# A change to a kernel

A Trainium2 kernel in raw Bass for eight cores. Each change is traced through the code before it is run; then its result is given, and at the end why.

## The inputs

From the reference program:

~~~python
kernel_name = 'mk_prb_d2_jaxref_r8_879a21'
~~~

The reference program's inputs, by name, type and shape, before any split over the cores:

~~~text
L0_attn_inputs: float32 [4, 512, 512]
L0_attn_conv_w: float32 [3, 512, 384]
L0_attn_conv_b: float32 [384]
L0_attn_wq: float32 [128, 16, 64]
L0_attn_bq: float32 [16, 64]
L0_attn_wk: float32 [128, 16, 64]
L0_attn_bk: float32 [16, 64]
L0_attn_wv: float32 [128, 16, 64]
L0_attn_bv: float32 [16, 64]
L0_attn_wo: float32 [16, 64, 128]
L0_attn_bo: float32 [128]
L0_attn_proj_w: float32 [128, 512]
L0_attn_proj_b: float32 [512]
L0_ffn_W_base: float32 [512, 512]
L0_ffn_b_base: float32 [512]
L0_ffn_W_router: float32 [8, 512]
L0_ffn_A_stack: float32 [8, 16, 512]
L0_ffn_B_stack: float32 [8, 512, 16]
L1_attn_wq: float32 [512, 512]
L1_attn_bq: float32 [512]
L1_attn_wk: float32 [512, 512]
L1_attn_bk: float32 [512]
L1_attn_wv: float32 [512, 512]
L1_attn_bv: float32 [512]
L1_attn_wl: float32 [512, 512]
L1_attn_bl: float32 [512]
L1_ffn_qweight_gu: uint32 [64, 2752]
L1_ffn_qzeros_gu: uint32 [4, 344]
L1_ffn_scales_gu: float32 [4, 2752]
L1_ffn_g_idx_gu: int32 [512]
L1_ffn_qweight_down: uint32 [172, 512]
L1_ffn_qzeros_down: uint32 [10, 64]
L1_ffn_scales_down: float32 [10, 512]
L1_ffn_g_idx_down: int32 [1376]
~~~

## The kernel

This version passes the check below. Parts that the changes do not touch are left out, as marked.

~~~python
import math
from contextlib import ExitStack
import concourse.bass as bass
from concourse import mybir
F32 = mybir.dt.float32
BF16 = mybir.dt.bfloat16
U32 = mybir.dt.uint32
U16 = mybir.dt.uint16
U8 = mybir.dt.uint8
I32 = mybir.dt.int32
ALU = mybir.AluOpType
ACT = mybir.ActivationFunctionType
AX_X = mybir.AxisListType.X
P = 128
CORES = 8
BATCH, SEQ, D = 4, 512, 512
L = BATCH * SEQ // CORES
HALVES = SEQ // L
NT = L // P
KD = D // P
EPS = 1e-5
TAPS = 3
LC = L + TAPS - 1
NTC = -(-LC // P)
W = 128
H0, DH0 = 16, 64
HG = 4
NHG = H0 // HG
NBLK = L // P
STEPS = NHG * NBLK
NPAIR = H0 * DH0 // P
NE, RANK = 8, 16
ER = NE * RANK
AR = ER + NE
LORA_SCALE = 32.0 / RANK
N_CONV = TAPS * KD * 3 * W
CONV_LOAD = 3 * 3 * W
N_CONV_LOADS = N_CONV // CONV_LOAD
R_WQ = 0
R_WK = R_WQ + H0 * DH0
R_WV = R_WK + H0 * DH0
R_AR = R_WV + H0 * DH0
R_BASE = R_AR + KD * AR
R_WO = R_BASE + KD * D
R_PROJ = R_WO + NPAIR * W
R_B = R_PROJ + D
N_REST = R_B + D
REST_LOADS = [(R_WQ, R_WK), (R_WK, R_WV), (R_WV, R_AR), (R_AR, R_BASE), (R_BASE, R_WO), (R_WO, R_PROJ), (R_PROJ, N_REST)]
H1, DH1 = 32, 16
N_W1 = 3 * KD * D
STAGE = 92 * 1024
KEYS_AT = 32768 + 4096 + 4096 + 16384
QPARTS = (0, 0, 0, 1, 1, 2)
KPARTS = (0, 1, 2, 0, 1, 0)
KS = len(QPARTS) * DH1
HPT = P // DH1
NQ = D // P
NQK = 2 * NQ
TPG = 4
NG = P // TPG
NCH = NT
HB = NG // 2
OB = 4
OA = NG // OB
INTER = 1376
FT = -(-INTER // P)
NPACK = 8
G_GU, G_D = D // P, INTER // P
GU_COLS = 2 * FT * P
GU_ROW = GU_COLS + GU_COLS // NPACK
D_ROW = D + D // NPACK
N_INDEX = KD + FT
C_SHIFT, C_LOW, C_ONES, N_CONTROL = N_INDEX, N_INDEX + 1, N_INDEX + 2, N_INDEX + 3
B_CONV, B_Q, B_K, B_V, B_O, B_Q1, B_K1 = 0, 3, 11, 19, 27, 28, 32
N_BF = 36
def spread(ap, n):
    return ap.unsqueeze(2).broadcast_to([ap.shape[0], ap.shape[1], n])
def by_place(ap):
    return ap.rearrange("p (c q g) -> p c q g", q=TPG, g=NG)
def by_token(ap):
    return ap.rearrange("p (c g q) -> p c q g", q=TPG, g=NG)
def carrier_of(nc, ctx, name):
    s = ctx.enter_context(nc.semaphore(name))
    return lambda eng: eng.sem_inc(s, 1)
SIZE = {F32: 4, BF16: 2, U32: 4, I32: 4}
SBUF_FIRST = 16512
class Sbuf:
    def __init__(self, nc):
        self.nc, self.next = nc, SBUF_FIRST
    def __call__(self, name, shape, dt, offset):
        return self.nc.alloc_sbuf_tensor_at(name, shape, dt, offset=offset)
    def bytes_of(self, shape, dt):
        return -(-math.prod(shape[1:]) * SIZE[dt] // 32) * 32
    def small(self, name, shape, dt=F32):
        t = self(name, shape, dt, self.next)
        self.next += self.bytes_of(shape, dt)
        return t
    def room(self, size):
        first = self.next
        self.next += size
        return first
    def row(self, offset, shapes):
        made = []
        for name, shape, dt in shapes:
            made.append(self(name, shape, dt, offset))
            offset += self.bytes_of(shape, dt)
        return made
def layer0(nc, ctx, at, ps, x, w_conv_in, w_rest_in, bias_f, proj_b, base_b, ident, ident_bf, causal, iota8,
           w1_in, gu_packed_in, d_packed_in, gu_table, d_table, index_in, keep):
    x1, idf, w_conv, xin, w1, gu, idx, w1_loaded, w, dpk, sh, bf = (keep[n] for n in "x1 idf w_conv xin w1 gu idx w1_loaded w_rest dpk sh bf".split())
    def sem(name):
        return ctx.enter_context(nc.semaphore(name))
    sb = at.small
    pk, zt = at.row(at.stage + KEYS_AT, (("pk", [P, KD, GU_COLS // 4], U32), ("zt", [P, 2, GU_COLS // 4], U32)))
# ... lines 115 to 125 left out
    sums = sb("sums", [P, 3, HG])
# ... lines 127 to 141 left out
    MM, SC, PT, AV = 0, 2, 6, 7
    BASE = SC
    CONV = (MM, MM + 1, PT)
    XT = SC
    carry = carrier_of(nc, ctx, "carrier")
    const_in, brow_in, ident_in, index_loaded = (sem(n) for n in "const_in brow_in ident_in index_loaded".split())
    conv_in = [sem(f"conv_in{n}") for n in range(N_CONV_LOADS)]
    rest_in = [sem(f"rest_in{n}") for n in range(len(REST_LOADS))]
    x_in = [sem(f"x_in{t}") for t in range(NTC)]
    res_in, packed_in = sem("res_in"), [sem(f"packed_in{k}") for k in range(KD)]
    gu_in = [sem(f"gu_in{k}") for k in range(KD)]
    zeroed, mhalf_set, brow_ready = sem("zeroed"), sem("mhalf_set"), sem("brow_ready")
    index_chain, index_ready, gu_nib, gu_z_turned, gu_z_split, gu_sum = (
        sem(n) for n in "index_chain index_ready gu_nib gu_z_turned gu_z_split gu_sum".split())
    gu_made, base_read = keep["gu_made"], sem("base_read")
    st_done, ve_ready, rstd_ready, xn_ready = sem("st_done"), sem("ve_ready"), sem("rstd_ready"), sem("xn_ready")
    xt_done, xT_act, xT_dve = sem("xt_done"), sem("xT_act"), sem("xT_dve")
# ... lines 159 to 162 left out
    sc_full, mx_ready, nmx_ready, exp_done = sem("sc_full"), sem("mx_ready"), sem("nmx_ready"), sem("exp_done")
    rsum_ready, prob_ready, tr_full, probT_ready = sem("rsum_ready"), sem("prob_ready"), sem("tr_full"), sem("probT_ready")
    av_done, o_ready, wo_done = sem("av_done"), sem("o_ready"), sem("wo_done")
    hT_full, hT_ready, a_ready = sem("hT_full"), sem("hT_ready"), sem("a_ready")
    res_ready, base_full, x1_ready, st1_done = sem("res_ready"), keep["base_full"], sem("x1_ready"), keep["st1_done"]
    N_CONST = 4
    S_ROUTER = (1, 2, 3, 4, 5, 6)
    R_STEPS = 13
    I_STEPS = 4
    EARLY, S_NIBBLES = 2, 2
    S_PREPARED = {3: 2}
    S_SCALED = {4: (2, 0), 5: (2, 1)}
    GATHER_AFTER = {2: 3, 3: 4}
    S_RESIDUAL = 4
    D_FIRST = 4 * R_AR // (4 * D_ROW)
    D_SECOND = 4 * R_WO // (4 * D_ROW)
    AHEAD = 2
    gi, shift_gu, low, ones = sh[:, 0:N_INDEX], *(sh[:, n:n + 1].bitcast(U32) for n in (C_SHIFT, C_LOW, C_ONES))
    def gu_turned(dve, k):
        z = gu[:, k, GU_COLS:GU_ROW].bitcast(U32)
        dve.wait_ge(gu_in[k], 16)
        dve.tensor_scalar(z, z, ones, None, ALU.bitwise_xor).then_inc(gu_z_turned, 1)
    def gu_split(dve, k):
        zv = gu[:, k, GU_COLS:GU_ROW].bitcast(U32).rearrange("p (b n) -> p b n", b=2 * FT)
        halves = zt[:, k % 2, :].rearrange("p (b h n) -> p b h n", b=2 * FT, h=2)
        dve.wait_ge(gu_z_turned, k + 1)
        if k >= 2:
            dve.wait_ge(gu_sum, k - 1)
        dve.tensor_scalar(halves[:, :, 0, :], zv, low, None, ALU.bitwise_and).then_inc(gu_z_split, 1)
        dve.tensor_scalar(halves[:, :, 1, :], zv, 4, low, ALU.logical_shift_right, ALU.bitwise_and).then_inc(gu_z_split, 1)
    def gu_summed(dve, k):
        dve.wait_ge(gu_nib, k + 1)
        dve.wait_ge(gu_z_split, 2 * k + 2)
        v = pk[:, k, :].bitcast(U16)
        dve.tensor_tensor(v, v, zt[:, k % 2, :].bitcast(U16), ALU.add).then_inc(gu_sum, 1)
    def gu_scaled(dve, k, half):
        c = slice(half * GU_COLS // 2, (half + 1) * GU_COLS // 2)
        dve.wait_ge(gu_sum, k + 1)
        v = gu[:, k, c]
        dve.scalar_tensor_tensor(v, pk[:, k, :].bitcast(U8)[:, c], 16.0, v, ALU.subtract, ALU.mult).then_inc(gu_made, 1)
    keep["gu_steps"] = (gu_turned, gu_split, gu_summed, gu_scaled)
    def mm_bank(use, hg=0):
        n = {"q": 3 * hg + (hg > 0), "k": 3 * hg + 1 + (hg > 0), "v": 3 * hg + 2 + (hg > 0), "ar": 3, "hT": 3 * NHG + 1, "wo": 3 * NHG + 2}[use]
        return MM + n % 2
    def score(s, h):
        return ps[:, SC + s % 2 * 2 + h % 2, h // 2 * P:(h // 2 + 1) * P]
    def tile_rows(t):
        return min(P, LC - t * P)
    def on_sync(sp):
        def packed(k):
            sp.dma_start(pk[:, k, :], gu_packed_in[:, k * GU_COLS // 4:(k + 1) * GU_COLS // 4]).then_inc(packed_in[k], 16)
        sp.dma_start(sh[:], index_in).then_inc(index_loaded, 16)
        for t in range(NTC):
            sp.dma_start(xin[0:tile_rows(t), t, :], x[t * P:t * P + tile_rows(t), :]).then_inc(x_in[t], 16)
        sp.dma_start(idf[:], ident).then_inc(ident_in, 16)
        sp.dma_start(w_conv[:, 0:CONV_LOAD], w_conv_in[:, 0:CONV_LOAD]).then_inc(conv_in[0], 16)
        for n in range(1, N_CONV_LOADS):
            c = slice(n * CONV_LOAD, (n + 1) * CONV_LOAD)
            sp.dma_start(w_conv[:, c], w_conv_in[:, c]).then_inc(conv_in[n], 16)
            if n <= EARLY:
                packed(n - 1)
        sp.dma_start(bf[:], bias_f).then_inc(const_in, 16)
        sp.dma_start(idb[:], ident_bf).then_inc(const_in, 16)
        sp.dma_start(neg[:], causal).then_inc(const_in, 16)
        sp.dma_start(io8[:], iota8).then_inc(const_in, 16)
        def rest(n):
            c = slice(*REST_LOADS[n])
            sp.dma_start(w[:, c], w_rest_in[:, c]).then_inc(rest_in[n], 16)
        for n in range(3):
            rest(n)
        rest(3)
        rest(4)
        rest(5)
        rest(6)
        for k in range(EARLY, KD):
            packed(k)
        sp.wait_ge(conv_full, 3)
        for n in range(3):
            c = slice(n * KD * D, (n + 1) * KD * D)
            sp.dma_start(w1[:, c], w1_in[:, c]).then_inc(w1_loaded[n], 16)
        sp.dma_start(x1[:], x[1:1 + L, :].rearrange("(t p) d -> p t d", p=P)).then_inc(res_in, 16)
        sp.dma_start(brow[:], bass.AP(proj_b.tensor, 0, [[0, P], [1, D]])).then_inc(brow_in, 16)
        sp.dma_start(brow2[:], bass.AP(base_b.tensor, 0, [[0, P], [1, D]])).then_inc(brow_in, 16)
        sp.dma_start(dpk[:].rearrange("p n c -> p (n c)"), d_packed_in).then_inc(keep["dpk_in"], 16)
    def on_pool(pool):
        def gather(k):
            pool.indirect_dma_start(gu[:, k, :], None, gu_table, bass.IndirectOffsetOnAxis(idx[:, k:k + 1], 0)).then_inc(gu_in[k], 16)
        pool.memset(mv[:], 0.0).then_inc(zeroed, 1)
        pool.memset(mhalf[:], -0.5).then_inc(mhalf_set, 1)
        pool.wait_ge(mhalf_set, 1)
        pool.wait_ge(ve_ready, 1)
        pool.tensor_tensor(rstd[:], veps[:], mhalf[:], ALU.pow).then_inc(rstd_ready, 1)
        pool.wait_ge(index_ready, 1)
        for k in range(KD):
            if k in GATHER_AFTER:
                pool.wait_ge(rest_in[GATHER_AFTER[k]], 16)
            gather(k)
        for s in range(STEPS):
            pool.wait_ge(rsum_ready, s + 1)
            pv = prob[:, s % 3, :].rearrange("p (h k) -> p h k", h=HG)
            pool.tensor_tensor(pv, pv, spread(rsum[:, s % 3, :], P), ALU.mult).then_inc(prob_ready, 1)
            if s == S_RESIDUAL:
                pool.wait_ge(brow_in, 32)
                pool.tensor_tensor(brow[:], brow[:], brow2[:], ALU.add).then_inc(brow_ready, 1)
                pool.wait_ge(brow_ready, 1)
# ... lines 268 to 272 left out
        for n in range(D_FIRST):
            pool.indirect_dma_start(keep["d"][:, n, :], None, d_table, bass.IndirectOffsetOnAxis(idx[:, KD + n:KD + n + 1], 0)).then_inc(keep["d_in"][n], 16)
        pool.wait_ge(base_read, 1)
        for n in range(D_FIRST, D_SECOND):
            pool.indirect_dma_start(keep["d"][:, n, :], None, d_table, bass.IndirectOffsetOnAxis(idx[:, KD + n:KD + n + 1], 0)).then_inc(keep["d_in"][n], 16)
    def on_act(act):
        def bias(col, r=slice(0, P)):
            return bf[r, col:col + 1]
        def queries(hg):
            act.wait_ge(q_full, hg + 1)
            for hp in range(2):
                act.activation(qh[:, 2 * hg + hp, :], ps[:, mm_bank("q", hg), hp * L:(hp + 1) * L], ACT.Identity,
                               bias=bias(B_Q + 2 * hg + hp)).then_inc(q_ready, 1)
        def exps(s):
            act.wait_ge(nmx_ready, s + 1)
            if s >= 3:
                act.wait_ge(tr_full, s - 2)
            for h in range(HG):
                e = act.activation(prob[:, s % 3, h * P:(h + 1) * P], score(s, h), ACT.Exp,
                                   bias=nmx[:, s % 3, h % 2, h // 2:h // 2 + 1], scale=DH0 ** -0.5, accum_out=sums[:, s % 3, h:h + 1])
            e.then_inc(exp_done, 1)
        def outputs(hg):
            act.wait_ge(av_done, NBLK * (hg + 1))
            for hp in range(2):
                act.activation(o[:, 2 * hg + hp, :], ps[:, AV, hp * L:(hp + 1) * L], ACT.Identity,
                               bias=bias(B_V + 2 * hg + hp)).then_inc(o_ready, 1)
# ... lines 299 to 324 left out
    def on_dve(dve):
# ... lines 326 to 340 left out
        def indices():
            def step(n, ins):
                ins.then_inc(index_chain, 1)
                dve.wait_ge(index_chain, n)
            dve.wait_ge(index_loaded, 16)
            step(1, dve.tensor_copy(gf[:], gi))
            parts = ((slice(0, KD), G_GU), (slice(KD, KD + FT), G_D))
            for c, g in parts:
                e = dve.tensor_scalar(gn[:, c], gf[:, c], 0.0, float(g), ALU.is_lt, ALU.mult)
            step(2, e)
            step(3, dve.tensor_tensor(gf[:], gf[:], gn[:], ALU.add))
            for c, g in parts:
                e = dve.tensor_scalar(gf[:, c], gf[:, c], 0.0, float(g - 1), ALU.max, ALU.min)
            step(I_STEPS, e)
            dve.tensor_copy(idx[:], gf[:]).then_inc(index_ready, 1)
        def gu_nibbles(k):
            dve.wait_ge(packed_in[k], 16)
            dve.tensor_scalar(pk[:, k, :], pk[:, k, :], shift_gu, low, ALU.logical_shift_right, ALU.bitwise_and).then_inc(gu_nib, 1)
        def keys(hg):
            dve.wait_ge(k_full, hg + 1)
            dve.tensor_tensor(kh[:, 2 * hg:2 * hg + 2, :], ps[:, mm_bank("k", hg), :].rearrange("p (n t) -> p n t", n=2),
                              spread(bf[:, B_K + 2 * hg:B_K + 2 * hg + 2], L), ALU.add).then_inc(k_ready, 1)
        def values(hg):
            dve.wait_ge(v_full, hg + 1)
            n = HG * DH0
            dve.tensor_copy(vh[:, :, hg * n:(hg + 1) * n], ps[:, mm_bank("v", hg), :].rearrange("p (b n) -> p b n", b=NBLK)).then_inc(v_ready, 1)
        def chain(n, ins):
            ins.then_inc(router_chain, 1)
            dve.wait_ge(router_chain, n)
        def router_shift():
            dve.wait_ge(har_ready, 1)
            chain(1, dve.tensor_reduce(rmx[:], har[:, :, ER:AR], AX_X, ALU.max))
            chain(2, dve.tensor_tensor(rp[:], har[:, :, ER:AR], spread(rmx[:], NE), ALU.subtract))
        def router_probs():
            dve.wait_ge(router_exp, 1)
            chain(3, dve.tensor_reduce(rs[:], rp[:], AX_X, ALU.add))
            chain(4, dve.reciprocal(rs[:], rs[:]))
            chain(5, dve.tensor_tensor(rp[:], rp[:], spread(rs[:], NE), ALU.mult))
        def router_top():
            carry(dve)
            for t in range(NT):
                top_i = dve.max(top[:, t, :], rp[:, t, :])
            chain(6, top_i)
            carry(dve)
            for t in range(NT):
                idx_i = dve.max_index(topi[:, t, :], top[:, t, :], rp[:, t, :])
            chain(7, idx_i)
        def router_share():
            dve.tensor_tensor(rs[:], top[:, :, 0], top[:, :, 1], ALU.add)
            chain(8, dve.tensor_copy(topf[:], topi[:]))
            chain(9, dve.reciprocal(rs[:], rs[:]))
            chain(10, dve.tensor_tensor(wsel[:], top[:, :, 0:2], spread(rs[:], 2), ALU.mult))
        def router_combine():
            iov = io8[:].rearrange("p (t e) -> p t e", t=NT)
            for j in range(2):
                e = dve.tensor_tensor(eq[:, j, :, :], iov, spread(topf[:, :, j], NE), ALU.is_equal)
            chain(11, e)
            for j in range(2):
                e = dve.tensor_tensor(eq[:, j, :, :], eq[:, j, :, :], spread(wsel[:, :, j], NE), ALU.mult)
            chain(12, e)
            chain(R_STEPS, dve.tensor_tensor(comb[:], eq[:, 0, :, :], eq[:, 1, :, :], ALU.add))
        def router_weigh():
            for t in range(NT):
                hv = har[:, t, 0:ER].rearrange("p (e r) -> p e r", e=NE)
                dve.scalar_tensor_tensor(hv, hv, LORA_SCALE, spread(comb[:, t, :], RANK), ALU.mult, ALU.mult).then_inc(comb_ready, 1)
        ROUTER = (router_shift, router_probs, router_top, router_share, router_combine, router_weigh)
        def maxes(s):
            dve.wait_ge(sc_full, s + 1)
            v = ps[:, SC + s % 2 * 2:SC + s % 2 * 2 + 2, 0:2 * P].rearrange("p e (n k) -> p e n k", n=HG // 2)
            dve.tensor_reduce(mx[:, s % 3], v, AX_X, ALU.max).then_inc(mx_ready, 1)
            dve.wait_ge(mx_ready, s + 1)
            if s >= 3:
                dve.wait_ge(exp_done, s - 2)
            dve.tensor_scalar(nmx[:, s % 3], mx[:, s % 3], -DH0 ** -0.5, None, ALU.mult).then_inc(nmx_ready, 1)
        def recips(s):
            dve.wait_ge(exp_done, s + 1)
            if s >= 3:
                dve.wait_ge(prob_ready, s - 2)
            dve.reciprocal(rsum[:, s % 3, :], sums[:, s % 3, :]).then_inc(rsum_ready, 1)
        def probT_copy(s):
            dve.wait_ge(tr_full, s + 1)
            if s >= 2:
                dve.wait_ge(av_done, s - 1)
            dve.tensor_copy(probT[:, s % 2, :], ps[:, PT, :]).then_inc(probT_ready, 1)
        indices()
        norm()
        for k in range(1, KD, 2):
            dve.wait_ge(xt_done, k + 1)
            dve.tensor_copy(xT[:, k, :], ps[:, XT + k, 0:LC]).then_inc(xT_dve, 1)
        for k in range(EARLY):
            gu_nibbles(k)
            gu_turned(dve, k)
            gu_split(dve, k)
            gu_summed(dve, k)
            for half in range(2):
                gu_scaled(dve, k, half)
        dve.wait_ge(const_in, 16 * N_CONST)
        for hg in range(AHEAD):
            keys(hg)
            values(hg)
        for s in range(STEPS + 3):
# ... lines 442 to 444 left out
                keys(s // NBLK + AHEAD)
            if 1 <= s <= STEPS:
                recips(s - 1)
            if 2 <= s < STEPS + 2:
                probT_copy(s - 2)
            if s % NBLK == 1 and s // NBLK + AHEAD < NHG:
                values(s // NBLK + AHEAD)
            if s in S_ROUTER:
                ROUTER[S_ROUTER.index(s)]()
            if s == S_NIBBLES:
                for k in range(EARLY, KD):
                    gu_nibbles(k)
            if s in S_PREPARED:
                gu_turned(dve, S_PREPARED[s])
                gu_split(dve, S_PREPARED[s])
                gu_summed(dve, S_PREPARED[s])
            if s in S_SCALED:
                gu_scaled(dve, *S_SCALED[s])
        for t in range(NT):
            dve.wait_ge(base_full, t + 1)
            dve.wait_ge(res_ready, NT)
            dve.tensor_tensor(x1[:, t, :], ps[:, BASE + t, :], x1[:, t, :], ALU.add).then_inc(x1_ready, 1)
            dve.wait_ge(x1_ready, t + 1)
            dve.bn_stats(keep["stats1"][:, t, :], x1[:, t, :]).then_inc(st1_done, 1)
            dve.wait_ge(st1_done, 2 * t + 1)
            carry(dve)
            dve.bn_aggr(keep["mv1"][:, t, :], keep["stats1"][:, t, :]).then_inc(st1_done, 1)
            dve.wait_ge(st1_done, 2 * t + 2)
            dve.tensor_scalar(keep["veps1"][:, t:t + 1], keep["mv1"][:, t, 1:2], EPS, None, ALU.add).then_inc(keep["ve1_ready"], 1)
    def on_pe(pe):
        def transposes_in():
            pe.wait_ge(xn_ready, NTC)
            for k in range(KD):
                for t in range(NTC):
                    r = tile_rows(t)
                    last = pe.transpose(ps[:, XT + k, t * P:t * P + r], xin[0:r, t, k * P:(k + 1) * P], idf[0:r, 0:r])
                last.then_inc(xt_done, 1)
        def convolution():
            for j in range(TAPS):
                for k in range(KD):
# ... lines 485 to 488 left out
                    if c % CONV_LOAD == 0:
                        pe.wait_ge(conv_in[c // CONV_LOAD], 16)
                    first, end = j + k == 0, j == TAPS - 1 and k == KD - 1
                    for m in range(3):
# ... lines 493 to 495 left out
        def project_q(hg):
            if hg == 0:
                pe.wait_ge(conv_ready, 1)
                pe.wait_ge(rest_in[0], 16)
            elif hg == 1:
                pe.wait_ge(v_ready, 1)
            else:
                pe.wait_ge(k_ready, hg)
            for hp in range(2):
                c = R_WQ + (2 * hg + hp) * P
                last = pe.matmul(ps[:, mm_bank("q", hg), hp * L:(hp + 1) * L], w[:, c:c + P], conv[:, 0, :], start=True, stop=True)
            last.then_inc(q_full, 1)
        def project_k(hg):
            if hg == 0:
                pe.wait_ge(conv_ready, 2)
                pe.wait_ge(rest_in[1], 16)
            elif hg == 1:
                pe.wait_ge(har_ready, 1)
            else:
                pe.wait_ge(v_ready, hg)
            for hp in range(2):
                c = R_WK + (2 * hg + hp) * P
                last = pe.matmul(ps[:, mm_bank("k", hg), hp * L:(hp + 1) * L], w[:, c:c + P], conv[:, 1, :], start=True, stop=True)
            last.then_inc(k_full, 1)
        def project_v(hg):
            pe.wait_ge(q_ready, 2 * hg + 2)
            if hg == 0:
                pe.wait_ge(conv_ready, 3)
                pe.wait_ge(rest_in[2], 16)
            n = HG * DH0
            for b in range(NBLK):
                last = pe.matmul(ps[:, mm_bank("v", hg), b * n:(b + 1) * n], conv[:, 2, b * P:(b + 1) * P],
                                 w[:, R_WV + hg * n:R_WV + (hg + 1) * n], start=True, stop=True)
            last.then_inc(v_full, 1)
        def tokens(t):
            return slice(1 + t * P, 1 + (t + 1) * P)
        def project_ar():
            pe.wait_ge(k_ready, 1)
            pe.wait_ge(rest_in[3], 16)
            for t in range(NT):
                for k in range(KD):
                    last = pe.matmul(ps[:, mm_bank("ar"), t * AR:(t + 1) * AR], xT[:, k, tokens(t)], w[:, R_AR + k * AR:R_AR + (k + 1) * AR],
                                     start=(k == 0), stop=(k == KD - 1))
            last.then_inc(ar_full, 1)
        def base(t):
            pe.wait_ge(exp_done, STEPS - 1)
            pe.wait_ge(rest_in[4], 16)
            for k in range(KD):
                last = pe.matmul(ps[:, BASE + t, :], xT[:, k, tokens(t)], w[:, R_BASE + k * D:R_BASE + (k + 1) * D], start=(k == 0), stop=False, skip_group_check=True)
            if t == NT - 1:
                last.then_inc(base_read, 1)
# ... lines 547 to 559 left out
        def transposes(s):
            pe.wait_ge(prob_ready, s + 1)
            if s >= 1:
                pe.wait_ge(probT_ready, s)
            for h in range(HG):
                last = pe.transpose(ps[:, PT, h * P:(h + 1) * P], prob[:, s % 3, h * P:(h + 1) * P], idf[:])
            last.then_inc(tr_full, 1)
        def weighted(s):
            hg, b = s // NBLK, s % NBLK
            pe.wait_ge(probT_ready, s + 1)
            if b == 0:
                pe.wait_ge(v_ready, hg + 1)
                if hg > 0:
                    pe.wait_ge(o_ready, 2 * hg)
            for h in range(HG):
                r, c = DH0 * (h % 2), h // 2 * L + b * P
                last = pe.matmul(ps[r:r + DH0, AV, c:c + P], vh[:, b, (hg * HG + h) * DH0:(hg * HG + h + 1) * DH0],
                                 probT[:, s % 2, h * P:(h + 1) * P], start=True, stop=True, skip_group_check=True)
            last.then_inc(av_done, 1)
        def out_proj(hg):
            pe.wait_ge(o_ready, 2 * hg + 2)
            if hg == 0:
                pe.wait_ge(v_ready, NHG)
                pe.wait_ge(rest_in[5], 16)
            for hp in range(2):
                n = 2 * hg + hp
                last = pe.matmul(ps[:, mm_bank("wo"), 0:L], w[:, R_WO + n * W:R_WO + (n + 1) * W], o[:, n, :], start=(n == 0), stop=(n == NPAIR - 1), skip_group_check=True)
            if hg == NHG - 1:
                last.then_inc(wo_done, 1)
        def adapters_turned():
            pe.wait_ge(comb_ready, NT)
            pe.wait_ge(k_ready, NHG)
            for t in range(NT):
                last = pe.transpose(ps[:, mm_bank("hT"), t * P:(t + 1) * P], har[:, t, 0:ER], idf[:])
            last.then_inc(hT_full, 1)
# ... lines 595 to 626 left out
        pe.wait_ge(hT_ready, 1)
        pe.wait_ge(rest_in[6], 16)
        for t in range(NT):
            pe.matmul(ps[:, BASE + t, :], hT[:, t * P:(t + 1) * P], w[:, R_B:R_B + D], start=False, stop=False, skip_group_check=True)
# ... lines 631 to 636 left out
def layer1(nc, ctx, at, ps, bias_f, bv1, d_table, qk_dram, out, keep):
    x1, idf, w1, gu, d, idx, mv, w1_loaded, dpk, sh, bf = (keep[n] for n in "x1 idf w1 gu d idx mv1 w1_loaded dpk sh bf".split())
    def sem(name):
        return ctx.enter_context(nc.semaphore(name))
    sb = at.small
    NH = 4
    third = 4 * KD * D
    yf, vT = at.row(at.w1, (("yf", [P, NCH, D], F32), ("vT", [P, NCH, D], F32)))
    S, = at.row(at.w1 + third, (("S", [P, NCH, NG, H1], F32),))
# ... lines 646 to 659 left out
    MM, ACC, SC, OUT = 0, 2, 4, 6
    TR, XT = SC, SC
# ... lines 662 to 671 left out
    def v_view(c):
        return vT[:, c, :].rearrange("p (d g) -> p g d", g=NG)
    def gu_tile(m, k, up):
        c = (2 * m + up) * P
        return gu[:, k, c:c + P]
    shift, low, ones = (sh[:, n:n + 1].bitcast(U32) for n in (C_SHIFT, C_LOW, C_ONES))
    M_SCORES, M_WEIGHTED, M_TURNED = (3, 4), (7, 8), (8, 9)
    LAG = 3
    D_SECOND = 4 * R_WO // (4 * D_ROW)
# ... lines 681 to 696 left out
    def on_pool(pool):
        def gather(n):
            pool.indirect_dma_start(d[:, n, :], None, d_table, bass.IndirectOffsetOnAxis(idx[:, KD + n:KD + n + 1], 0)).then_inc(d_in[n], 16)
        def last_qk(u):
            pool.wait_ge(s_["mid_ready"], u + 1)
            pool.tensor_tensor(qk3[:, u, 2, :], rf[:, u % 2, :], qk3[:, u, 1, :], ALU.subtract).then_inc(s_["lo_ready"], 1)
        def v_rest(c):
            pool.wait_ge(s_["vh_ready"], c + 1)
            pool.tensor_tensor(v_view(c), v_view(c), vp3[:, c, :, 0, :], ALU.subtract).then_inc(s_["vr_ready"], 1)
        def v_last(c):
            pool.wait_ge(s_["vm_ready"], c + 1)
            pool.tensor_tensor(vp3[:, c, :, 2, :], v_view(c), vp3[:, c, :, 1, :], ALU.subtract).then_inc(s_["vl_ready"], 1)
        def normalise(c):
            pool.wait_ge(s_["rs_ready"], c + 1)
            pool.tensor_tensor(S[:, c, :, :], S[:, c, :, :], spread(rs[:, c, :], H1), ALU.mult).then_inc(s_["p_ready"], 1)
        def last_part(c):
            pool.wait_ge(s_["pm_ready"], c + 1)
            pool.tensor_tensor(pp[:, c, 2, :], T[:, c, :], pp[:, c, 1, :], ALU.subtract).then_inc(s_["pl_ready"], 1)
        def context(c):
            pool.wait_ge(s_["ct_ready"], c + 1)
            v = x1[:, c, :].rearrange("p (h d) -> p h d", d=DH1)
            pool.tensor_tensor(v, v, ct[:, 0, :, :].rearrange("p d h -> p h d"), ALU.add).then_inc(s_["x1c_ready"], 1)
        pool.memset(mhalf[:], -0.5).then_inc(s_["mhalf_set1"], 1)
        pool.wait_ge(s_["mhalf_set1"], 1)
        for t in range(NT):
            pool.wait_ge(keep["ve1_ready"], t + 1)
            pool.tensor_tensor(rstd[:, t:t + 1], veps[:, t:t + 1], mhalf[:, t:t + 1], ALU.pow).then_inc(s_["rstd_ready1"], 1)
        pool.wait_ge(keep["base_full"], NT)
        for n in range(D_SECOND, FT):
            gather(n)
        for u in range(NQK):
            last_qk(u)
            g = slice(u % NQ * (NG // NQ), (u % NQ + 1) * (NG // NQ))
            pool.memset(vb[:, u // NQ, g].rearrange("p g n q w d -> p (g n q w d)").bitcast(U32), 0).then_inc(s_["zeroed1"], 1)
        for c in range(NCH):
            v_rest(c)
            v_last(c)
        after = {3: (normalise, 0), 4: (normalise, 1), 5: (last_part, 0), 6: (last_part, 1), 9: (context, 0), 10: (context, 1)}
        for f, c in ((normalise, 0), (normalise, 1), (last_part, 0), (last_part, 1), (context, 0), (context, 1)):
            f(c)
    def on_act(act):
        def qk_parts(u):
            act.wait_ge(s_["qk_full"], u + 1)
            act.activation(qk3[:, u, 0, :], ps[:, MM + u % 2, 0:L], ACT.Identity, bias=bf[:, B_Q1 + u:B_Q1 + u + 1]).then_inc(s_["hi_ready"], 1)
            act.wait_ge(s_["r_ready"], u + 1)
            act.activation(qk3[:, u, 1, :], rf[:, u % 2, :], ACT.Copy).then_inc(s_["mid_ready"], 1)
        def v_first(c):
            act.wait_ge(s_["vT_ready"], c + 1)
            act.activation(vp3[:, c, :, 0, :], v_view(c), ACT.Copy).then_inc(s_["vh_ready"], 1)
        def v_mid(c):
            act.wait_ge(s_["vr_ready"], c + 1)
            act.activation(vp3[:, c, :, 1, :], v_view(c), ACT.Copy).then_inc(s_["vm_ready"], 1)
        def place_l(c):
            act.wait_ge(s_["vl_ready"], c + 1)
            act.wait_ge(s_["zeroed1"], NQK)
            for q in range(TPG):
                r = slice(32 * q, 32 * q + 32)
                last = act.activation(vb[r, c, :, 1, q, 0, :], vp3[r, c, :, 2, :], ACT.Copy)
            last.then_inc(s_["v_l_placed"], 1)
        def exps(c):
            act.wait_ge(s_["sub_ready"], 2 * c + 2)
            v = S[:, c, :, :].rearrange("p g t -> p (g t)")
            act.activation(v, v, ACT.Exp, scale=DH1 ** -0.5).then_inc(s_["exp_ready"], 1)
        def prob_hi(c):
            act.wait_ge(s_["T_ready"], c + 1)
            act.wait_ge(s_["sc_full1"], NCH)
            act.activation(pp[:, c, 0, :], T[:, c, :], ACT.Copy).then_inc(s_["ph_ready"], 1)
        def prob_mid(c):
            act.wait_ge(s_["T_rest"], c + 1)
            act.activation(pp[:, c, 1, :], T[:, c, :], ACT.Copy).then_inc(s_["pm_ready"], 1)
        def o_copy(c):
            act.wait_ge(s_["av_done1"], c + 1)
            if c > 0:
                act.wait_ge(s_["otr_full"], c)
            for hf in range(2):
                act.activation(osb[:, :, 2 * hf:2 * hf + 2, :].rearrange("p a b h -> p b a h"),
                               ps[:, OUT + hf, :].rearrange("p (b a h) -> p b a h", b=2, h=H1), ACT.Copy).then_inc(s_["o_ready1"], 1)
        def gate_tanh(m):
            act.wait_ge(s_["gu_full"], m + 1)
            if m >= 2:
                act.wait_ge(s_["gs_done"], m - 1)
            act.activation(th[:, m % 2, :], ps[:, MM + m % 2, 0:L], ACT.Tanh, scale=0.5).then_inc(s_["th_done"], 1)
        for k in range(0, KD, 2):
            act.wait_ge(s_["xt_done1"], k + 1)
            act.activation(by_place(xT[:, k, :]), by_token(ps[:, XT + k, 0:L]), ACT.Copy).then_inc(s_["xT_act1"], 1)
        for u in range(NQK):
            qk_parts(u)
        for c in range(NCH):
            v_first(c)
            v_mid(c)
        gate_tanh(0)
        for c in range(NCH):
            place_l(c)
        at = {3: ((exps, 0),), 4: ((exps, 1),), 5: ((prob_hi, 0), (prob_mid, 0)), 6: ((prob_hi, 1), (prob_mid, 1)), 7: ((o_copy, 0),), 8: ((o_copy, 1),)}
        for m in range(FT):
            if m > 0:
                gate_tanh(m)
            for f, c in at.get(m, ()):
                f(c)
    def on_dve(dve):
        def norm():
            for t in range(NT):
                dve.wait_ge(s_["rstd_ready1"], t + 1)
                dve.tensor_scalar(xn[:, t, :].rearrange("p (b r) -> p b r", b=NPACK), x1[:, t, :].rearrange("p (r b) -> p b r", b=NPACK),
                                  mv[:, t, 0:1], rstd[:, t:t + 1], ALU.subtract, ALU.mult).then_inc(s_["xn_ready1"], 1)
        def rest(u):
            dve.wait_ge(s_["hi_ready"], u + 1)
            if u >= 2:
                dve.wait_ge(s_["lo_ready"], u - 1)
            dve.scalar_tensor_tensor(rf[:, u % 2, :], ps[:, MM + u % 2, 0:L], bf[:, B_Q1 + u:B_Q1 + u + 1], qk3[:, u, 0, :], ALU.add, ALU.subtract).then_inc(s_["r_ready"], 1)
        def value_rows(c):
            dve.wait_ge(const_in, 16)
            dve.wait_ge(s_["v_full1"], c + 1)
            dve.tensor_tensor(yf[:, c, :], ps[:, MM + c % 2, :], bvb[:], ALU.add).then_inc(s_["y_ready"], 1)
            dve.wait_ge(s_["y_ready"], c + 1)
            dve.transpose(vT[:, c, :], yf[:, c, :]).then_inc(s_["vT_ready"], 1)
        def place_hm(c):
            dve.wait_ge(s_["vm_ready"], c + 1)
            dve.wait_ge(s_["zeroed1"], NQK)
            for q in range(TPG):
                r = slice(32 * q, 32 * q + 32)
                last = dve.tensor_copy(vb[r, c, :, 0, q, :, :], vp3[r, c, :, 0:2, :])
            last.then_inc(s_["v_hm_placed"], 1)
        def max_sub(c):
            dve.wait_ge(s_["sc_full1"], c + 1)
            for hf in range(2):
                g = slice(hf * HB, (hf + 1) * HB)
                v = ps[:, SC + hf, :].rearrange("p (g t) -> p g t", t=H1)
                dve.tensor_reduce(mx[:, c, g], v, AX_X, ALU.max).then_inc(s_["mx_ready1"], 1)
            for hf in range(2):
                g = slice(hf * HB, (hf + 1) * HB)
                v = ps[:, SC + hf, :].rearrange("p (g t) -> p g t", t=H1)
                dve.wait_ge(s_["mx_ready1"], 2 * c + 2)
                dve.tensor_tensor(S[:, c, g, :], v, spread(mx[:, c, g], H1), ALU.subtract).then_inc(s_["sub_ready"], 1)
        def sums(c):
            dve.wait_ge(s_["exp_ready"], c + 1)
            dve.tensor_reduce(sm[:, c, :], S[:, c, :, :], AX_X, ALU.add).then_inc(s_["sum_ready"], 1)
            dve.wait_ge(s_["sum_ready"], c + 1)
            dve.reciprocal(rs[:, c, :], sm[:, c, :]).then_inc(s_["rs_ready"], 1)
        def turn(c):
            dve.wait_ge(s_["p_ready"], c + 1)
            dve.transpose(T[:, c, :], S[:, c, :, :].rearrange("p g t -> p (g t)")).then_inc(s_["T_ready"], 1)
        def prob_rest(c):
            dve.wait_ge(s_["ph_ready"], c + 1)
            dve.tensor_tensor(T[:, c, :], T[:, c, :], pp[:, c, 0, :], ALU.subtract).then_inc(s_["T_rest"], 1)
        def fold(c):
            dve.wait_ge(s_["otr_full"], c + 1)
            if c > 0:
                dve.wait_ge(s_["ct_ready"], c)
            for hf in range(2):
                v = ps[:, TR + hf, :].rearrange("p (n w d) -> p n d w", w=2, d=DH1)
                dve.tensor_reduce(cx[:, hf * HB:(hf + 1) * HB, :], v, AX_X, ALU.add).then_inc(s_["cx_ready"], 1)
            dve.wait_ge(s_["cx_ready"], 2 * c + 2)
            if c > 0:
                dve.wait_ge(s_["x1c_ready"], c)
            dve.transpose(ct[:, 0, :, :].rearrange("p d h -> p (d h)"), cx[:].rearrange("p n d -> p d n")).then_inc(s_["ct_ready"], 1)
        def d_nibbles():
            dve.wait_ge(keep["dpk_in"], 16)
            v = dpk[:].rearrange("p n c -> p (n c)")
            dve.tensor_scalar(v, v, shift, low, ALU.logical_shift_right, ALU.bitwise_and).then_inc(s_["d_nib"], 1)
        def d_prepared():
            for n in range(FT):
                dve.wait_ge(d_in[n], 16)
            z, half = d[:, :, D:D_ROW].bitcast(U32), D // NPACK
            dve.tensor_scalar(z, z, ones, None, ALU.bitwise_xor).then_inc(s_["d_z_turned"], 1)
            dve.wait_ge(s_["d_z_turned"], 1)
            dve.wait_ge(s_["lo_ready"], NQK)
            dve.tensor_scalar(dzt[:, :, 0:half], z, low, None, ALU.bitwise_and).then_inc(s_["d_z_split"], 1)
            dve.tensor_scalar(dzt[:, :, half:2 * half], z, 4, low, ALU.logical_shift_right, ALU.bitwise_and).then_inc(s_["d_z_split"], 1)
            dve.wait_ge(s_["d_nib"], 1)
            dve.wait_ge(s_["d_z_split"], 2)
            v = dpk[:].rearrange("p n c -> p (n c)").bitcast(U16)
            dve.tensor_tensor(v, v, dzt[:].rearrange("p n c -> p (n c)").bitcast(U16), ALU.add).then_inc(s_["d_sum"], 1)
        def d_scaled(n):
            dve.wait_ge(s_["d_sum"], 1)
            v = d[:, n, 0:D]
            dve.scalar_tensor_tensor(v, dpk[:, n, :].bitcast(U8), 16.0, v, ALU.subtract, ALU.mult).then_inc(s_["d_made"], 1)
        def gated(m):
            b = m % 2
            dve.wait_ge(s_["th_done"], m + 1)
            dve.scalar_tensor_tensor(gs[:, b, :], th[:, b, :], 1.0, ps[:, MM + b, 0:L], ALU.add, ALU.mult).then_inc(s_["gs_done"], 1)
            dve.wait_ge(s_["gs_done"], m + 1)
            if m >= NH:
                dve.wait_ge(s_["down_done"], m - NH + 1)
            dve.tensor_tensor(by_token(h[:, m % NH, :]), by_place(gs[:, b, :]), by_place(ps[:, MM + b, L:2 * L]), ALU.mult).then_inc(s_["h_ready"], 1)
        norm()
        for k in range(1, KD, 2):
            dve.wait_ge(s_["xt_done1"], k + 1)
            dve.tensor_copy(by_place(xT[:, k, :]), by_token(ps[:, XT + k, 0:L])).then_inc(s_["xT_dve1"], 1)
        d_nibbles()
        turned, split, summed, scaled = keep["gu_steps"]
        k = KD - 1
        between = {1: ((turned, (k,)), (split, (k,))), 2: ((summed, (k,)),), 3: ((scaled, (k, 0)),), 5: ((scaled, (k, 1)),)}
        for u in range(NQK):
            rest(u)
            for f, a in between.get(u, ()):
                f(dve, *a)
        for c in range(NCH):
            value_rows(c)
        d_prepared()
        gated(0)
        for c in range(NCH):
            place_hm(c)
        d_scaled(0)
        before = {3: ((max_sub, 0),), 4: ((sums, 0), (max_sub, 1)), 5: ((turn, 0), (sums, 1), (prob_rest, 0)), 6: ((turn, 1), (prob_rest, 1))}
        after = {8: ((fold, 0),), 9: ((fold, 1),)}
        for m in range(FT):
            if m > 0:
                gated(m)
            for f, c in before.get(m, ()):
                f(c)
            if m + 1 < FT:
                d_scaled(m + 1)
            for f, c in after.get(m, ()):
                f(c)
        for t in range(NT):
            dve.wait_ge(s_["down_done"], FT + t)
            dve.wait_ge(s_["x1c_ready"], NCH)
            v = x1[:, t, :].rearrange("p (i b) -> p b i", b=2)
            dve.scalar_tensor_tensor(v, ps[:, ACC + t, :].rearrange("p (b i) -> p b i", b=2), 0.5, v, ALU.mult, ALU.add).then_inc(s_["y_done"], 1)
    def on_pe(pe):
        def transposes_in():
            pe.wait_ge(s_["xn_ready1"], NT)
            for k in range(KD):
                for t in range(NT):
                    last = pe.transpose(ps[:, XT + k, t * P:(t + 1) * P], xn[:, t, k * P:(k + 1) * P], idf[:])
                last.then_inc(s_["xt_done1"], 1)
        def project_qk(u):
            if u % NQ == 0:
                pe.wait_ge(w1_loaded[u // NQ], 16)
            if u >= 2:
                pe.wait_ge(s_["r_ready"], u - 1)
            for k in range(KD):
                if u == 0:
                    pe.wait_ge(s_["xT_act1"], k // 2 + 1)
                    pe.wait_ge(s_["xT_dve1"], (k + 1) // 2)
                c = (u // NQ * KD + k) * D + u % NQ * P
                last = pe.matmul(ps[:, MM + u % 2, 0:L], w1[:, c:c + P], xT[:, k, :], start=(k == 0), stop=(k == KD - 1))
            last.then_inc(s_["qk_full"], 1)
        def project_v(c):
            pe.wait_ge(w1_loaded[2], 16)
            pe.wait_ge(s_["r_ready"], NQK - 1 + c)
            for k in range(KD):
                n = (2 * KD + k) * D
                last = pe.matmul(ps[:, MM + c % 2, :], xT[:, k, c * P:(c + 1) * P], w1[:, n:n + D], start=(k == 0), stop=(k == KD - 1))
            last.then_inc(s_["v_full1"], 1)
        def scores(c):
            pe.wait_ge(qk_in, 16 * (len(QPARTS) + len(KPARTS)))
            if c > 0:
                pe.wait_ge(s_["sub_ready"], 2 * c)
            for g in range(NG):
                for q in range(TPG):
                    t = c * P + NG * q + g
                    col = (g % HB) * H1
                    last = pe.matmul(ps[32 * q:32 * q + 32, SC + g // HB, col:col + H1], qb[:, :, t], kb[:, :, t],
                                     start=True, stop=True, skip_group_check=True)
            last.then_inc(s_["sc_full1"], 1)
# ... lines 954 to 967 left out
        def transposes_out(c):
            pe.wait_ge(s_["o_ready1"], 2 * c + 2)
            if c == 0:
                pe.wait_ge(s_["sub_ready"], 2 * NCH)
            else:
                pe.wait_ge(s_["cx_ready"], 2 * c)
            for n in range(OA):
                last = pe.transpose(ps[:, TR + n // 4, (n % 4) * P:(n % 4 + 1) * P], osb[:, n, :, :].rearrange("p b h -> p (b h)"), idf[:])
            last.then_inc(s_["otr_full"], 1)
        def gate_up(m):
            if m == 0:
                pe.wait_ge(keep["gu_made"], 2 * KD)
            if m < 2:
                pe.wait_ge(s_["y_ready"], m + 1)
            else:
                pe.wait_ge(s_["h_ready"], m - 1)
            for up in range(2):
                for k in range(KD):
                    last = pe.matmul(ps[:, MM + m % 2, up * L:(up + 1) * L], gu_tile(m, k, up), xT[:, k, :], start=(k == 0), stop=(k == KD - 1))
            last.then_inc(s_["gu_full"], 1)
        def down(n):
            pe.wait_ge(s_["h_ready"], n + 1)
            pe.wait_ge(s_["d_made"], n + 1)
            for t in range(NT):
                last = pe.matmul(ps[:, ACC + t, :], h[:, n % NH, t * P:(t + 1) * P], d[:, n, 0:D], start=(n == 0), stop=(n == FT - 1), skip_group_check=True)
                if t == NT - 1 or n == FT - 1:
                    last.then_inc(s_["down_done"], 1)
# ... lines 995 to 1012 left out
def block_kernel(nc, x, w_conv_in, w_rest_in, bias_f, proj_b, base_b, w1_in, bv1, gu_packed_in, gu_table, d_packed_in, d_table, index_in,
                 ident, ident_bf, causal, iota8, out):
    qk_dram = nc.dram_tensor("qk_dram", [2, NQ, 3, P, L], BF16, kind="Internal").ap()
    with ExitStack() as ctx:
        at = Sbuf(nc)
        keep = {"x1": at.small("x1", [P, NT, D]), "idf": at.small("idf", [P, P]), "gu": at.small("gu", [P, KD, GU_ROW]),
                "idx": at.small("idx", [P, N_INDEX], U32), "sh": at.small("sh", [P, N_CONTROL], I32),
                "stats1": at.small("stats1", [P, NT, 6]), "mv1": at.small("mv1", [P, NT, 2]), "veps1": at.small("veps1", [P, NT]), "dpk": at.small("dpk", [P, FT, D // 4], U32), "bf": at.small("bf", [P, N_BF])}
        at.w1 = at.room(4 * N_W1)
        keep["w_conv"], keep["xin"] = at.row(at.w1, (("w_conv", [P, N_CONV], F32), ("xin", [P, NTC, D], F32)))
        keep["w1"] = at("w1", [P, N_W1], F32, at.w1)
        at.rest = at.room(max(4 * N_REST, 4 * FT * (D_ROW + D // 4)))
        keep["w_rest"], keep["d"] = at("w_rest", [P, N_REST], F32, at.rest), at("d", [P, FT, D_ROW], F32, at.rest)
        at.stage = at.room(STAGE)
        keep["d_in"] = [ctx.enter_context(nc.semaphore(f"d_in{n}")) for n in range(FT)]
        keep["w1_loaded"] = [ctx.enter_context(nc.semaphore(f"w1_loaded{n}")) for n in range(3)]
        for n in ("gu_made", "dpk_in", "base_full", "st1_done", "ve1_ready"):
            keep[n] = ctx.enter_context(nc.semaphore(n))
        ps = ctx.enter_context(nc.psum_tensor("ps", [P, 8, 512], F32))
# ... lines 1032 to 1036 left out
            def _(sp):
                first_layer[0](sp)
                second_layer[0](sp)
            @block.gpsimd
            def _(pool):
                first_layer[1](pool)
                second_layer[1](pool)
            @block.scalar
            def _(act):
                first_layer[2](act)
                second_layer[2](act)
            @block.vector
            def _(dve):
                first_layer[3](dve)
                second_layer[3](dve)
            @block.tensor
            def _(pe):
                first_layer[4](pe)
                second_layer[4](pe)
def tiles(a):
    import numpy as np
    return np.ascontiguousarray(a.reshape(-1, P, a.shape[1]).transpose(1, 0, 2).reshape(P, -1))
def column_order():
    import numpy as np
    f = row_order()
    return np.stack([np.where(f < INTER, up * INTER + f, 2 * INTER).reshape(FT, P) for up in range(2)], 1).reshape(-1)
def row_order():
    import numpy as np
    return np.concatenate([m * P + 2 * np.arange(P // 2) + half for m in range(FT) for half in range(2)])
def byte_planes(a):
    import numpy as np
    return np.ascontiguousarray(a).view(np.uint8).reshape(*a.shape, 4)
def words(a):
    import numpy as np
    return np.ascontiguousarray(a).view(np.uint32)
def kernel(**inputs):
# ... lines 1073 to 1104 left out
    shared = {
# ... lines 1106 to 1110 left out
        "causal": np.tile(above, (1, HG)), "iota8": np.tile(np.arange(NE, dtype=np.float32), (P, NT)),
# ... lines 1112 to 1116 left out
    args = {k: nc.dram_tensor(k, v.shape, mybir.dt.from_np(v.dtype), kind="ExternalInput").ap() for k, v in cores[0].items()}
    out = nc.dram_tensor("out", [L, D], F32, kind="ExternalOutput").ap()
# ... lines 1119 to 1122 left out
~~~

## The check

Each version is built for the chip and then run in the instruction-level simulator with its race detector on. The run must end, and the outputs must be finite and agree with the reference within bounds. A version can fail by a data race, a semaphore race, a deadlock, NaN or inf, wrong values, a read of memory that it has not written, or a refusal by the build. The simulator fills memory that was never written with NaN and refuses most reads of bytes that still belong to an earlier tile.

## Change 1, to the kernel above

~~~diff
--- before.py
+++ after.py
@@ -169,15 +169,18 @@
     S_ROUTER = (1, 2, 3, 4, 5, 6)
     R_STEPS = 13
     I_STEPS = 4
-    EARLY, S_NIBBLES = 2, 2
-    S_PREPARED = {3: 2}
-    S_SCALED = {4: (2, 0), 5: (2, 1)}
-    GATHER_AFTER = {2: 3, 3: 4}
+    EARLY = 2
+    S_PREPARED = {5: 2}
+    S_SCALED = {6: (2, 0), 7: (2, 1)}
+    GATHER_AFTER = {1: conv_in[2], 2: rest_in[3], 3: rest_in[4]}
     S_RESIDUAL = 4
     D_FIRST = 4 * R_AR // (4 * D_ROW)
     D_SECOND = 4 * R_WO // (4 * D_ROW)
     AHEAD = 2
     gi, shift_gu, low, ones = sh[:, 0:N_INDEX], *(sh[:, n:n + 1].bitcast(U32) for n in (C_SHIFT, C_LOW, C_ONES))
+    def gu_nibbles(dve, k):
+        dve.wait_ge(packed_in[k], 16)
+        dve.tensor_scalar(pk[:, k, :], pk[:, k, :], shift_gu, low, ALU.logical_shift_right, ALU.bitwise_and).then_inc(gu_nib, 1)
     def gu_turned(dve, k):
         z = gu[:, k, GU_COLS:GU_ROW].bitcast(U32)
         dve.wait_ge(gu_in[k], 16)
@@ -200,7 +203,7 @@
         dve.wait_ge(gu_sum, k + 1)
         v = gu[:, k, c]
         dve.scalar_tensor_tensor(v, pk[:, k, :].bitcast(U8)[:, c], 16.0, v, ALU.subtract, ALU.mult).then_inc(gu_made, 1)
-    keep["gu_steps"] = (gu_turned, gu_split, gu_summed, gu_scaled)
+    keep["gu_steps"] = (gu_nibbles, gu_turned, gu_split, gu_summed, gu_scaled)
     def mm_bank(use, hg=0):
         n = {"q": 3 * hg + (hg > 0), "k": 3 * hg + 1 + (hg > 0), "v": 3 * hg + 2 + (hg > 0), "ar": 3, "hT": 3 * NHG + 1, "wo": 3 * NHG + 2}[use]
         return MM + n % 2
@@ -232,10 +235,10 @@
             rest(n)
         rest(3)
         rest(4)
+        packed(2)
         rest(5)
         rest(6)
-        for k in range(EARLY, KD):
-            packed(k)
+        packed(3)
         sp.wait_ge(conv_full, 3)
         for n in range(3):
             c = slice(n * KD * D, (n + 1) * KD * D)
@@ -250,12 +253,13 @@
         pool.memset(mv[:], 0.0).then_inc(zeroed, 1)
         pool.memset(mhalf[:], -0.5).then_inc(mhalf_set, 1)
         pool.wait_ge(mhalf_set, 1)
+        pool.wait_ge(index_ready, 1)
+        gather(0)
         pool.wait_ge(ve_ready, 1)
         pool.tensor_tensor(rstd[:], veps[:], mhalf[:], ALU.pow).then_inc(rstd_ready, 1)
-        pool.wait_ge(index_ready, 1)
-        for k in range(KD):
+        for k in range(1, KD):
             if k in GATHER_AFTER:
-                pool.wait_ge(rest_in[GATHER_AFTER[k]], 16)
+                pool.wait_ge(GATHER_AFTER[k], 16)
             gather(k)
         for s in range(STEPS):
             pool.wait_ge(rsum_ready, s + 1)
@@ -353,9 +357,6 @@
                 e = dve.tensor_scalar(gf[:, c], gf[:, c], 0.0, float(g - 1), ALU.max, ALU.min)
             step(I_STEPS, e)
             dve.tensor_copy(idx[:], gf[:]).then_inc(index_ready, 1)
-        def gu_nibbles(k):
-            dve.wait_ge(packed_in[k], 16)
-            dve.tensor_scalar(pk[:, k, :], pk[:, k, :], shift_gu, low, ALU.logical_shift_right, ALU.bitwise_and).then_inc(gu_nib, 1)
         def keys(hg):
             dve.wait_ge(k_full, hg + 1)
             dve.tensor_tensor(kh[:, 2 * hg:2 * hg + 2, :], ps[:, mm_bank("k", hg), :].rearrange("p (n t) -> p n t", n=2),
@@ -428,7 +429,7 @@
             dve.wait_ge(xt_done, k + 1)
             dve.tensor_copy(xT[:, k, :], ps[:, XT + k, 0:LC]).then_inc(xT_dve, 1)
         for k in range(EARLY):
-            gu_nibbles(k)
+            gu_nibbles(dve, k)
             gu_turned(dve, k)
             gu_split(dve, k)
             gu_summed(dve, k)
@@ -451,10 +452,8 @@
                 values(s // NBLK + AHEAD)
             if s in S_ROUTER:
                 ROUTER[S_ROUTER.index(s)]()
-            if s == S_NIBBLES:
-                for k in range(EARLY, KD):
-                    gu_nibbles(k)
             if s in S_PREPARED:
+                gu_nibbles(dve, S_PREPARED[s])
                 gu_turned(dve, S_PREPARED[s])
                 gu_split(dve, S_PREPARED[s])
                 gu_summed(dve, S_PREPARED[s])
@@ -781,13 +780,12 @@
             act.activation(by_place(xT[:, k, :]), by_token(ps[:, XT + k, 0:L]), ACT.Copy).then_inc(s_["xT_act1"], 1)
         for u in range(NQK):
             qk_parts(u)
-        for c in range(NCH):
-            v_first(c)
-            v_mid(c)
+        v_first(0)
+        v_mid(0)
+        v_first(1)
         gate_tanh(0)
-        for c in range(NCH):
-            place_l(c)
-        at = {3: ((exps, 0),), 4: ((exps, 1),), 5: ((prob_hi, 0), (prob_mid, 0)), 6: ((prob_hi, 1), (prob_mid, 1)), 7: ((o_copy, 0),), 8: ((o_copy, 1),)}
+        v_mid(1)
+        at = {1: ((place_l, 0),), 2: ((place_l, 1),), 3: ((exps, 0),), 4: ((exps, 1),), 5: ((prob_hi, 0), (prob_mid, 0)), 6: ((prob_hi, 1), (prob_mid, 1)), 7: ((o_copy, 0),), 8: ((o_copy, 1),)}
         for m in range(FT):
             if m > 0:
                 gate_tanh(m)
@@ -862,6 +860,8 @@
             dve.wait_ge(s_["d_z_turned"], 1)
             dve.wait_ge(s_["lo_ready"], NQK)
             dve.tensor_scalar(dzt[:, :, 0:half], z, low, None, ALU.bitwise_and).then_inc(s_["d_z_split"], 1)
+        def d_summed():
+            z, half = d[:, :, D:D_ROW].bitcast(U32), D // NPACK
             dve.tensor_scalar(dzt[:, :, half:2 * half], z, 4, low, ALU.logical_shift_right, ALU.bitwise_and).then_inc(s_["d_z_split"], 1)
             dve.wait_ge(s_["d_nib"], 1)
             dve.wait_ge(s_["d_z_split"], 2)
@@ -884,9 +884,9 @@
             dve.wait_ge(s_["xt_done1"], k + 1)
             dve.tensor_copy(by_place(xT[:, k, :]), by_token(ps[:, XT + k, 0:L])).then_inc(s_["xT_dve1"], 1)
         d_nibbles()
-        turned, split, summed, scaled = keep["gu_steps"]
+        nibbles, turned, split, summed, scaled = keep["gu_steps"]
         k = KD - 1
-        between = {1: ((turned, (k,)), (split, (k,))), 2: ((summed, (k,)),), 3: ((scaled, (k, 0)),), 5: ((scaled, (k, 1)),)}
+        between = {0: ((nibbles, (k,)),), 1: ((turned, (k,)), (split, (k,))), 2: ((summed, (k,)),), 3: ((scaled, (k, 0)),), 5: ((scaled, (k, 1)),)}
         for u in range(NQK):
             rest(u)
             for f, a in between.get(u, ()):
@@ -895,17 +895,15 @@
             value_rows(c)
         d_prepared()
         gated(0)
-        for c in range(NCH):
-            place_hm(c)
-        d_scaled(0)
-        before = {3: ((max_sub, 0),), 4: ((sums, 0), (max_sub, 1)), 5: ((turn, 0), (sums, 1), (prob_rest, 0)), 6: ((turn, 1), (prob_rest, 1))}
+        d_summed()
+        before = {1: ((place_hm, 0), (d_scaled, 0)), 2: ((place_hm, 1), (d_scaled, 1)), 3: ((max_sub, 0),), 4: ((sums, 0), (max_sub, 1)), 5: ((turn, 0), (sums, 1), (prob_rest, 0)), 6: ((turn, 1), (prob_rest, 1))}
         after = {8: ((fold, 0),), 9: ((fold, 1),)}
         for m in range(FT):
             if m > 0:
                 gated(m)
             for f, c in before.get(m, ()):
                 f(c)
-            if m + 1 < FT:
+            if 2 < m + 1 < FT:
                 d_scaled(m + 1)
             for f, c in after.get(m, ()):
                 f(c)
~~~

### Trace

1. Hunks in order.
 - Constants: `S_NIBBLES` goes; `S_PREPARED` moves to s=5, `S_SCALED` to 6 and 7. `GATHER_AFTER` now holds semaphores and gains `1: conv_in[2]`.
 - `gu_nibbles(dve, k)` moves to layer0 scope (`pk`, `packed_in`, `gu_nib`), and `gu_steps` has five entries.
 - SP: `packed(2)` goes between `rest(4)` and `rest(5)`; `packed(3)` stays after `rest(6)`.
 - Pool: `gather(0)` precedes the rstd pow; the remaining gathers start at k=1.
 - DVE layer0: the local `gu_nibbles` is removed and the calls now pass `dve`; nibbles(2) runs at s=5.
 - ACT layer1: `v_mid(1)` follows `gate_tanh(0)`; `place_l` moves to m=1 and m=2.
 - DVE layer1: nibbles(3) at u=0; `d_prepared` is split and `d_summed` added; `place_hm` and `d_scaled` are moved into `before`; the loop condition is now `2 < m + 1 < FT`.

2. Constants and names. N_CONV = 3·4·3·128 = 4608 and CONV_LOAD = 1152, so there are 4 loads and `conv_in[2]` exists. `conv_in` and `rest_in` are made above `GATHER_AFTER`. `S_NIBBLES` has no remaining printed use. STEPS = 4·2 = 8 and the loop runs s = 0..10, so 5, 6 and 7 are all reached.

3. SP queue. `packed(2)` and `packed(3)` write separate slices of `pk`, 704 words each, with their own semaphores. Both are issued before `sp.wait_ge(conv_full, 3)`, so their issue depends on no compute. Closed.

4. Pool start: can `index_ready` before `ve_ready` block? DVE calls `indices()` before `norm()`. `indices()` waits only on `index_loaded` and its own chain. The `zeroed` memset is ahead of the wait on Pool, so a hidden wait on it in norm would be met. `gather(0)` reads `idx` after `tensor_copy(idx[:], gf[:]).then_inc(index_ready, 1)` and writes `gu[:, 0, :]`, a buffer with its own room. The conv_in[2] wait depends only on a load issued early by SP. No cycle here.

5. Nibbles in layer0. k=0 and 1: `gu_nib` reaches 2. At s=5: nibbles(2) waits `packed_in[2]`, giving gu_nib 3. turned(2) waits `gu_in[2]`; split(2) waits gu_z_turned 3 and gu_sum 1; summed(2) waits gu_nib 3 and gu_z_split 6. scaled(2,0) at s=6 and (2,1) at s=7 wait gu_sum 3. All these increments come earlier on DVE, except the DMAs, which are issued.

6. Nibbles in layer1. At u=0 `nibbles(dve, 3)` gives gu_nib 4. At u=1 come turned and split(3), with gu_z_split 8; at u=2 summed(3) waits gu_nib 4. Does `pk[3]` survive until then? The previous code already used `pk[:, 3, :]` at u=2, 3 and 5, so its bytes were live over that span. The five-name unpacking matches the tuple. gu_made reaches 8 at u=5, which is what `gate_up(0)` needs.

7. ACT order. v_first(0), v_mid(0), v_first(1) give vh_ready 2. Pool does v_rest(0), v_last(0) (vm_ready 1), v_rest(1) (vh_ready 2), and then waits vm_ready 2. gate_tanh(0) waits gu_full 1; gate_up(0) needs gu_made 8 and y_ready 1. Does DVE need v_mid(1) before gated(0)? DVE runs value_rows(0), value_rows(1), d_prepared, gated(0), with no vm_ready wait among them. ACT then reaches v_mid(1), whose vr_ready 2 comes from Pool's v_rest(1). This closes, apart from the PE issue order in left-out lines 995 to 1012.

8. place_l and place_hm. At m=1 ACT runs gate_tanh(1), then place_l(0), which waits vl_ready 1. DVE runs gated(1), then place_hm(0), which waits vm_ready 1. At m=2 place_hm(1) waits vm_ready 2, signalled before gate_tanh(1). Both placements write different parts of `vb`: term index 1 for l, index 0 for hm. Their consumers in `weighted` are left out.

9. d preparation. `d_prepared` writes the first half of `dzt` and raises d_z_split to 1; `d_summed` recomputes `z, half`, writes the second half, giving 2, and then waits for 2 and for d_nib 1. `dzt` has its place in left-out lines, so its neighbours cannot be checked. d_sum 1 precedes every d_scaled on DVE.

10. Count the `d_scaled` calls. FT = ceil(1376/128) = 11, and `down` runs for tiles 0..10 as the final `down_done` wait implies. Previously there was `d_scaled(0)`, then `if m + 1 < FT: d_scaled(m + 1)` for m=0..9: tiles 1..10, 11 increments in all.
 Now, with `before` and the loop condition:
 - m=0: nothing in `before`; 2 < 1 is false.
 - m=1: `(d_scaled, 0)`; 2 < 2 is false.
 - m=2: `(d_scaled, 1)`; 2 < 3, so d_scaled(3).
 - m=3: max_sub(0), then d_scaled(4).
 - m=9: d_scaled(10). m=10: 11 < 11 is false.
 Tiles scaled: 0, 1, 3, 4, 5, 6, 7, 8, 9, 10. Tile 2 is never scaled, and neither later `before` entries nor `after` names it.

11. Follow the semaphore. Each call does `.then_inc(s_["d_made"], 1)`, so the total is 10. The PE waits `pe.wait_ge(s_["d_made"], n + 1)`. down(2) needs 3, which d_scaled(3) supplies, so it multiplies by an unscaled tile 2 and the sum goes finite but wrong. down(3) needs 4, met after d_scaled(4). down(9) needs 10, met by d_scaled(10). down(10) needs 11, and no printed line adds another.

12. Consequence. down(10) never issues, so down_done stays at 10. DVE's tail `dve.wait_ge(s_["down_done"], FT + t)` needs 11 for t=0 and stalls as well; y_done is never raised, so the outputs are never completed. Does a race come earlier through tile 2? Its gather was waited by `dve.wait_ge(d_in[n], 16)` in d_prepared, and no writer runs beside down(2)'s read. Later tiles are each scaled before the count that admits them.

13. Forecast. The unscaled tile 2 would be wrong values, but the run cannot end: down(10) waits for d_made 11 when only 10 increments exist, on every schedule. That makes a hang the expected first failure. The remaining uncertainty is in left-out PE lines and buffer placements.

Verdict before the run: it deadlocks (chance of passing: 2 in 100).

### Result

The version deadlocked.

~~~text
DeadlockException: Deadlock detected!
simulate(): machine quiescent with 13 timeline(s) still parked — deadlock:
  Core 0: PE is stuck at I-2033 (Matmult, kernel.py:990): d_made (Sem248) is 10 and must be >= 11. Everything found on this core that adds to it has run; DVE I-953 (TensorScalarPtr, kernel.py:873) is the last in program order.
  Core 0: SP is stuck at I-195 (DMACopy, kernel.py:694): y_done (Sem243) is 0 and must be >= 1. DVE I-968 (TensorScalarPtr, kernel.py:914) would add 1, but comes 1 instruction after I-967, where DVE is stuck; 1 more instruction would add to it.
  Core 0: ACT is stuck at I-2041 (EventSemaphore, just after kernel.py:777): barrier_Pool_Activation_PE_DVE_SP_release (Sem97) is 0 and must be >= 1. PL I-2050 (EventSemaphore) would add 4, but comes 1 instruction after I-2049, where PL is stuck.
  Core 0: PL is stuck at I-2049 (EventSemaphore, just after kernel.py:717): barrier_Pool_Activation_PE_DVE_SP_gather (Sem96) is 1 and must be >= 4. PE I-2042 (Drain, just after kernel.py:990) would add 1, but comes 3 instructions after I-2033, where PE is stuck; 2 more instructions would add to it.
  Core 0: DVE is stuck at I-967 (EventSemaphore, just before kernel.py:914): down_done (Sem242) is 10 and must be >= 11. PE I-2033 (Matmult, kernel.py:990) would add 1, but PE is stuck at it; 1 more instruction would add to it.
~~~

## Trying a fix

Steps 10 to 12 found this fault: PE's `d_made` 10 against 11 at I-2033 is the missing `d_scaled(2)`, and DVE's `down_done` 10 against 11 follows. For `d_made` alone to admit each tile rightly, the call must stand between tiles 1 and 3, because `d_made` only counts; relaxing the loop condition would scale tile 2 before tile 1.

~~~diff
--- before.py
+++ after.py
@@ -897,5 +897,5 @@
         gated(0)
         d_summed()
-        before = {1: ((place_hm, 0), (d_scaled, 0)), 2: ((place_hm, 1), (d_scaled, 1)), 3: ((max_sub, 0),), 4: ((sums, 0), (max_sub, 1)), 5: ((turn, 0), (sums, 1), (prob_rest, 0)), 6: ((turn, 1), (prob_rest, 1))}
+        before = {1: ((place_hm, 0), (d_scaled, 0)), 2: ((place_hm, 1), (d_scaled, 1), (d_scaled, 2)), 3: ((max_sub, 0),), 4: ((sums, 0), (max_sub, 1)), 5: ((turn, 0), (sums, 1), (prob_rest, 0)), 6: ((turn, 1), (prob_rest, 1))}
         after = {8: ((fold, 0),), 9: ((fold, 1),)}
         for m in range(FT):
~~~

DVE now scales tiles 0 to 10 in order, so `d_made` reaches 11 and each count admits exactly the tiles already scaled. No new semaphore or buffer is added; the call's own wait for `d_sum` is already met. `down(1)` and `down(2)` are admitted at m=2, before `gated(5)` and `gated(6)` need them. The remaining risk is in the left-out placement of `dzt` and the left-out PE order; the first run passed nearly all of both without a race report. Chance of passing: 93 in 100.

The patched version passed the check.

The run confirms that the eleventh `d_scaled` call lets the kernel end with values within bounds and no race reported; the patched version was not run on a chip. The patch cures the fault: tile 2 is scaled between tiles 1 and 3. It adds no wait except the call's own for `d_sum`, already met, and gives up no part of the change. The left-out placement of `dzt` and PE order, to which the try left a risk, stay unread, and no run tested any hunk of the change alone.

## Why change 1 failed

The code gives the rule: `d_made` counts finished tiles without naming them, so its count alone admits `down(n)` rightly only if DVE scales every tile once, in index order. Before the change, `d_scaled(0)` and then `d_scaled(m + 1)` under `if m + 1 < FT:` ensured that. A chip would hang on the failing version too, since the Trainium skill's page "Debugging Trainium Hangs" lists unsatisfiable semaphore waits as a cause (not run).

The trace in hindsight. The forecast was right, and by the real cause. Step 10 decided it by listing the scaled tiles, and steps 11 and 12 carried the count to the waits that the message shows. Steps 7, 8 and 9 left PE issue order, the consumers of `vb` and the place of `dzt` to left-out lines; the patched version keeps those moves, and the simulator accepted them, which settles nothing about the chip. The wrong values of step 11, from `down(2)` reading an unscaled tile, follow from the code but were not reported, as the failing run never finished; the patched version does not have that fault.

To carry over. When calls are moved out of a loop into a schedule table and the loop's guard is narrowed, list every index that the two together cover, in the order in which they run, and compare the number of increments with the consumer's largest wait.
